# A change to a kernel

A Trainium2 kernel in Tile. Each change is traced through the code before it is run; then its result is given, and at the end why.

## The inputs

From the reference program:

~~~python
kernel_name = 'mk_decoder_preln_d1_seqx_r4_2af991'
~~~

The reference program's inputs, by name, type and shape:

~~~text
x: float32 [4, 512, 512]
ctx_2048: float32 [4, 64, 512]
L0_attn_Wq: float32 [2048, 512]
L0_attn_Wk: float32 [2048, 512]
L0_attn_Wv: float32 [2048, 512]
L0_attn_Wa: float32 [16, 512]
L0_attn_Wb: float32 [16, 512]
L0_attn_Wg: float32 [2048, 512]
L0_attn_Wo: float32 [512, 2048]
L0_attn_cw_q: float32 [2048, 4]
L0_attn_cb_q: float32 [2048]
L0_attn_cw_k: float32 [2048, 4]
L0_attn_cb_k: float32 [2048]
L0_attn_cw_v: float32 [2048, 4]
L0_attn_cb_v: float32 [2048]
L0_attn_A_log: float32 [16]
L0_attn_dt_bias: float32 [16]
L0_attn_norm_w: float32 [2048]
L0_xattn_Wq: float32 [512, 512]
L0_xattn_bq: float32 [512]
L0_xattn_Wkv: float32 [512, 1024]
L0_xattn_bkv: float32 [1024]
L0_xattn_Wp: float32 [512, 512]
L0_xattn_bp: float32 [512]
L0_ffn_ln1_w: float32 [512]
L0_ffn_ln2_w: float32 [512]
L0_ffn_wq: float32 [512, 2048]
L0_ffn_wk: float32 [512, 512]
L0_ffn_wv: float32 [512, 512]
L0_ffn_wo: float32 [2048, 512]
L0_ffn_qnorm_w: float32 [2048]
L0_ffn_knorm_w: float32 [512]
L0_ffn_router_w: float32 [512, 8]
L0_ffn_router_bias: float32 [8]
L0_ffn_wg: float32 [8, 512, 256]
L0_ffn_wu: float32 [8, 512, 256]
L0_ffn_wd: float32 [8, 256, 512]
~~~

## The kernel

This version passes the check below. Parts that the changes do not touch are left out, as marked.

~~~python
import itertools
from contextlib import ExitStack
import numpy as np
import concourse.bass as bass
import concourse.tile as tile
from concourse import mybir
from concourse._compat import with_exitstack
F32 = mybir.dt.float32
BF16 = mybir.dt.bfloat16
AF = mybir.ActivationFunctionType
ALU = mybir.AluOpType
AX = mybir.AxisListType
PSUM = bass.MemoryType.PSUM
DRAM = bass.MemoryType.DRAM
P = 128
B, S, D = 4, 512, 512
NT = B * S // P
TB = S // P
KD = D // P
H1 = 16
HG = 2
NHG = H1 // HG
VD = H1 * P
M = 256
H2, HD2 = 16, 32
MAGIC = 1.5 * 2.0**23
LN255 = float(np.log(255.0))
H3, KV3, RD = 16, 4, 64
# ... lines 29 to 35 stand in the diff
    r, c = np.arange(P)[:, None], np.arange(P)[None, :]
    t[:, C_ID] = r == c
    ta[:, C_UP] = r <= c
    ta[:, C_LO] = r > c
# ... lines 40 to 46 stand in the diff
    cos, sin = np.cos(ang), np.sin(ang)
    rope = np.concatenate([cos, cos, -sin, sin], axis=1).reshape(TB, P, P)
    t[:, C_ROPE : C_ROPE + TB] = rope.transpose(1, 0, 2)
    t[:, C_RANK, :NE] = np.arange(NE, 0, -1)
    t[:, C_RANK, NE : 2 * NE] = np.arange(NE) * B * S
# ... lines 52 to 55 left out
    n = NE * (B * S + P) // P
    rows = np.zeros((P, n, 2), np.float32)
    rows[:, :, 0] = B * S + (np.arange(P * n) % P).reshape(P, n)
    t[:, C_LIST:].reshape(P, -1)[:, : 2 * n] = rows.reshape(P, 2 * n)
    return ta, t
def row(ap, shape):
    return ap.partition_broadcast(shape[0])
@with_exitstack
def decoder(ctx: ExitStack, tc: tile.TileContext, a: dict, out: bass.AP):
# ... lines 65 to 67 left out
    const = ctx.enter_context(tc.tile_pool(name="const", bufs=1))
    tab = const.tile([P, C_LIST, P], F32, name="tab")
    nc.scalar.dma_start(tab[:, C_ID, :], a["tables"][:, C_ID, :])
    ident = tab[:, C_ID, :]
    ident_i = const.tile([P, P], BF16, name="ident_i")
    nc.vector.tensor_copy(ident_i, ident)
    x_sv = const.tile([P, KD], F32, name="x_sv")
    mhalf = const.tile([P, 64], F32, name="mhalf")
    nc.vector.memset(mhalf, -0.5)
    def over(ap, n):
        return ap.unsqueeze(1).to_broadcast([P, n, ap.shape[1]])
    def along(ap, n):
# ... lines 80 to 86 stand in the diff
        n = src.shape[1]
        mv = pool.tile([P, 4, 2], F32, name="ln_mv")
        for i in range(n):
            st = pool.tile([P, 6], F32, name="ln_st")
            nc.vector.bn_stats(st, src[:, i, :])
            nc.vector.bn_aggr(mv[:, i, :], st)
# ... lines 93 to 95 left out
        for i in range(n):
            nc.vector.tensor_scalar(dst[:, i, :], src[:, i, :], mv[:, i, 0:1], rs[:, i : i + 1], ALU.subtract, ALU.mult)
    def chain(*gs):
        for g in gs:
            yield from g
    steps = {"first_o": 3, "cross": 30, "qkv": 12, "rest_of": 4, "route": 10, "load": 26}
    steps.update((f"attention{c}", n) for c, n in enumerate((37, 41, 53, 57)))
    def weave(*streams):
        todo = []
        for n, stream in enumerate(streams):
            stream = list(stream)
            todo.append([stream[0][0], n, 0, stream])
        while todo:
            t = min(todo, key=lambda t: t[:2])
            _, length, g, kind = t[3][0]
# ... lines 111 to 123 left out
        for _ in range(n):
            yield
    def run(*gs):
        for g in gs:
            for _ in g:
                pass
# ... lines 130 to 132 left out
    def turns(*gs):
        gs = [(g, n) for g, n in gs if g is not None]
        while gs:
# ... lines 136 to 139 left out
            gs = left
            yield
    dram = ctx.enter_context(tc.tile_pool(name="dram", bufs=1, space=DRAM))
# ... lines 143 to 146 left out
    def transposed(src, pool, name, bufs=2):
        kind, eye = (F32, ident) if src.dtype == F32 else (BF16, ident_i)
        tp = p_b.tile([P, KD, P], kind, name="pb")
        for kd in range(KD):
# ... lines 151 to 154 left out
    def levels(dst, src, s, n, width, pool, by=1.0):
# ... lines 156 to 166 left out
    x_kT_d, x_val_d = dram.tile([P, 3, KD, M], BF16, name="x_kT_d"), dram.tile([P, 2, D], BF16, name="x_val_d")
    ao = ctx.enter_context(tc.tile_pool(name="a_o", bufs=2))
# ... lines 169 to 182 left out
        pq = p_b.tile([P, D], F32, name="pb")
        for kd in range(KD):
# ... lines 185 to 195 left out
    def back(i):
# ... lines 197 to 199 left out
        def scores(g0, r0, out):
            ps = [p_b.tile([P, 2, M], F32, name="pb") for _ in range(2)]
# ... lines 202 to 224 left out
            tp = p_b.tile([P, 2, 2, 2, P], BF16, name="pb")
# ... lines 226 to 233 left out
        def weighted(g0, eTs):
            both_ = wz.tile([P, 2, 2, P], F32, name="x_by", bufs=1)
            wide, by = both_[:, 0], both_[:, 1]
# ... lines 237 to 239 left out
            ts = p_b.tile([P, 2, P], F32, name="pb")
# ... lines 241 to 243 left out
            pa = p_b.tile([P, 2, P], F32, name="pb")
# ... lines 245 to 252 left out
        for u in range(5):
# ... lines 254 to 263 left out
            if u > 0:
                yield from turned(es.pop(0), eTs)
            if u in (2, 4):
                yield from weighted(u - 2, eTs)
                eTs.clear()
        pw = p_b.tile([P, D], F32, name="pb")
        for kd in range(KD):
            nc.tensor.matmul(pw, aT[:, kd, :], wpj[:, kd, :], start=kd == 0, stop=kd == KD - 1)
# ... lines 272 to 277 left out
    with ExitStack() as st:
        keep = st.enter_context(tc.tile_pool(name="a_keep", bufs=1))
        seq = st.enter_context(tc.tile_pool(name="a_seq", bufs=2))
        live = st.enter_context(tc.tile_pool(name="a_live", bufs=6))
        w2 = st.enter_context(tc.tile_pool(name="a_2", bufs=2))
        small = st.enter_context(tc.tile_pool(name="a_small", bufs=4))
        second = st.enter_context(ExitStack())
        s2 = second.enter_context(tc.tile_pool(name="a_s2", bufs=1))
# ... lines 286 to 296 stand in the diff
        cb = pp[:, 192:240].rearrange("p (m h) -> p m h", m=3)
        nw = pp[:, 240:256]
        wab = keep.tile([P, KD, 32], F32, name="wab")
        nc.scalar.dma_start(wab, a["a_wab"])
        fold = keep.tile([P, 32], F32, name="fold")
        dtb = keep.tile([P, H1], F32, name="dtb")
        nc.scalar.dma_start(dtb, row(a["a_dt"], [P, H1]))
        alog = keep.tile([P, H1], F32, name="alog")
        nc.scalar.dma_start(alog, row(a["a_alog"], [P, H1]))
        CH = 129 * P
        BLK = 32 * P + 32
        SLOTS = 3
        at_d = [dram.tile([HG * TB, CH], F32, name=f"at_d{n}") for n in range(SLOTS)]
# ... lines 310 to 315 stand in the diff
            for t in inv_d:
                for d in t:
                    nc.sync.dma_start(d.rearrange("c (p x) -> p c x", p=P), over(zero, HG * TB))
        NB, CG = HG * TB * 4, 32 // GRP
        elim = [s2.tile([2 * GRP * NB] + s, F32, name=n) for n, s in (("iA", [32, 32]), ("iT", [32, CG]), ("iW", [(16 // GRP + 1) * 16]))]
        Yd = [keep.tile([P, TB, 64], F32, name=f"Y{n}") for n in range(2)]
# ... lines 322 to 328 left out
        def chunks(t):
            return t.rearrange("p c j -> p (c j)")
        def scale(dst, src, by, p):
            for c in range(TB):
                nc.scalar.activation(dst[:, c, :], src[:, c, :], AF.Identity, scale=by[:, p * TB + c : p * TB + c + 1])
        def behind(engine):
            return tc.issue_after(next(i for i in reversed(nc.cur_bb.bb.instructions) if i.engine == engine))
        for n in range(3):
            nc.vector.tensor_tensor(fold, ident[:, 0:32] if n == 0 else fold, ident[:, (n + 1) * 32 : (n + 2) * 32], ALU.add)
        seqs = {}
        def prologue(b):
            x = []
            def load(c):
                t = ao.tile([P, D], F32, name="xa", bufs=4) if b == 0 and c > 1 else ao.tile([P, D], F32, name="x_in", bufs=2)
                nc.sync.dma_start(t, x_t[:, b * TB + c, :])
                x.append(t)
            for c in range(TB if b == 0 else 2):
                load(c)
# ... lines 347 to 349 left out
            for g in norms_of[: TB if b == 0 else 1]:
                next(g)
            if b:
                yield
            for c in range(TB):
                t = x[c]
                run(norms_of[c])
                if b:
                    yield
                    if c + 1 < TB:
# ... lines 360 to 366 stand in the diff
                    nc.tensor.transpose(tp[:, kd, :], t[:, kd * P : (kd + 1) * P], ident)
                nc.scalar.copy(xnT[:, :, c * P : (c + 1) * P], tp)
                if b > 0 and c + 2 < TB:
                    load(c + 2)
                    norms_of.append(layernorm(x[c + 2].unsqueeze(1), x[c + 2].unsqueeze(1), small))
                yield
            parts = p_b.tile([P, S], F32, name="pb")
            for kd in range(KD):
                nc.tensor.matmul(parts[kd * 32 : (kd + 1) * 32, :], wab[:, kd, :], xnT[:, kd, :], start=True, stop=True)
            quarters = w2.tile([P, S], F32, name="cv", bufs=5)
            nc.scalar.copy(quarters, parts)
            yield
# ... lines 379 to 385 stand in the diff
            nc.vector.scalar_tensor_tensor(y, g_a, -1.0, g_a, ALU.mult, ALU.min)
            nc.scalar.activation(y, y, AF.Exp)
            yield
            nc.vector.tensor_scalar(w, y, 2.0, None, ALU.add)
# ... lines 390 to 399 left out
            nc.vector.scalar_tensor_tensor(y, g_a, 0.0, y, ALU.max, ALU.add)
            nc.vector.scalar_tensor_tensor(y, y, -1.0, along(alog, TB), ALU.mult, ALU.mult)
            nc.vector.tensor_scalar(lg, y, -200.0, None, ALU.max)
            yield
            lgf = lg.rearrange("p h i -> p (h i)")
            pg = p_b.tile([P, 3, H1 * TB], F32, name="pb")
            for n, m in enumerate((C_UP, C_LO, C_ONE)):
# ... lines 407 to 413 left out
            nc.vector.tensor_scalar(z, z, MAGIC, MAGIC, ALU.add, ALU.subtract)
# ... lines 415 to 422 left out
            n2 = small.tile([P, H1, TB], mybir.dt.int32, name="n2", bufs=1)
# ... lines 424 to 427 left out
            tp = p_b.tile([H1 * TB, 2, P], F32, name="pb")
            nc.tensor.transpose(tp[:, 0, :], w.rearrange("p h i -> p (h i)"), ident)
            nc.tensor.transpose(tp[:, 1, :], gam.rearrange("p h i -> p (h i)"), ident)
            gr = w2.tile([P, TB * 64], F32, name="Y6").rearrange("p (n t) -> p n t", n=2)[0 : H1 * TB]
            nc.scalar.copy(gr, tp)
            nc.gpsimd.memset(gr[:, 0, 0:1], 0.0)
            for n in range(2):
# ... lines 435 to 448 stand in the diff
            pj = p_b.tile([P, S], F32, name="pb")
            for kd in range(KD):
                nc.tensor.matmul(pj, wt[:, kd, p * P : (p + 1) * P], xnT[:, kd, :], start=kd == 0, stop=kd == KD - 1)
                if kd == 1:
                    yield
            if m == 3:
                nc.scalar.activation(dst, pj, AF.Silu)
                yield
                return
            ac = w2.tile([P, S], F32, name="cv", bufs=5)
            nc.scalar.activation(ac, pj, AF.Identity, bias=cb[:, m, h : h + 1], scale=cw[:, m, h, 3:4])
            yield
            for j in range(1, 4):
                nc.vector.scalar_tensor_tensor(ac[:, j:], pj[:, : S - j], cw[:, m, h, 3 - j : 4 - j], ac[:, j:], ALU.mult, ALU.add)
                if j == 2:
                    yield
            nc.scalar.activation(ac if dst is None else dst, ac, AF.Silu)
            return ac
        keys, pairs = {}, {}
# ... lines 468 to 488 stand in the diff
                    nc.tensor.transpose(tp[:, c, :], kT[p][:, c * P : (c + 1) * P], ident)
                t = s1.tile([P, TB, P], F32, name="ktok")
                nc.scalar.copy(t, tp)
                kt.append(t)
                for c in range(TB):
                    nc.scalar.activation(tp[:, c, :], tp[:, c, :], AF.Square, accum_out=ss[:, p * TB + c : p * TB + c + 1])
                yield
            rk, ee, ke = (small.tile([P, HG * TB], F32, name=n, bufs=2) for n in ("rk", "ee", "ke"))
            nr = small.tile([P, HG * TB], F32, name="nr", bufs=4)
# ... lines 498 to 500 left out
            nc.gpsimd.tensor_tensor(ee, rk, rk, ALU.mult)
            nc.gpsimd.tensor_tensor(ee, ee, flat(beta), ALU.mult)
            nc.gpsimd.tensor_tensor(ke, ee, flat(gend), ALU.mult)
            nc.gpsimd.tensor_tensor(nr, ss, rk, ALU.mult)
# ... lines 505 to 511 stand in the diff
            for p in range(HG):
                scale(em[p], em[p], ee, p)
                pk = p_b.tile([P, TB, P], F32, name="pb")
                for c in range(TB):
                    k_ = kT[p][:, c * P : (c + 1) * P]
                    nc.tensor.matmul(pk[:, c, :], k_, k_, start=True, stop=True)
                at = live.tile([P, TB, P], F32, name="at", bufs=4)
                ats.append(at)
                nc.vector.scalar_tensor_tensor(at, pk, -1.0, em[p], ALU.mult, ALU.mult)
                nc.sync.dma_start(squares(at_d[m % SLOTS][p * TB : (p + 1) * TB]), at)
# ... lines 522 to 558 stand in the diff
                    nc.tensor.matmul(pss[c * 32 : (c + 1) * 32, p, :], tab_a[:, C_ONE, 0:32], sq[p][:, c * P : (c + 1) * P], start=True, stop=True)
            sr = small.tile([P, HG, P], F32, name="sr", bufs=1)
            nc.scalar.copy(sr, pss)
            rq = small.tile([P, HG * TB], F32, name="rq", bufs=2)
            for p in range(HG):
                nc.sync.dma_start(rq[p * P // HG : (p + 1) * P // HG, :], sr[:, p, :].rearrange("(c x) (n k) -> x c n k", x=32, k=HG * TB)[0])
            yield
            product(1)
# ... lines 567 to 573 stand in the diff
            A, T, W = (t[m % 2 * nb : (m % 2 + 1) * nb] for t in elim)
            nc.sync.dma_start(T.rearrange("p t j -> p (t j)"), a["a_tables"][0:nb, C_INV:N_TAB_A, :].rearrange("p a b -> p (a b)"))
            for g in range(GRP):
                nc.sync.dma_start(A[g * NB : (g + 1) * NB], blocks(at_d[m % SLOTS]))
            inverses[m] = (A, T, W, ats)
        def stage2_inverse(m):
            nb = GRP * NB
            A, T, W, ats = inverses.pop(m)
            eng = nc.vector if m < 2 else nc.gpsimd
            for i in range(31):
                n, w = 31 - i, i // GRP + 1
                u = W[:, : n * w].rearrange("p (a b) -> p a b", a=n)
                eng.tensor_tensor(u, A[:, i, i + 1 :].unsqueeze(2).to_broadcast([nb, n, w]), T[:, i, :w].unsqueeze(1).to_broadcast([nb, n, w]), ALU.mult)
                eng.tensor_tensor(T[:, i + 1 :, :w], T[:, i + 1 :, :w], u, ALU.add)
                yield i
            dT, dX = inv_d[m % 2]
            with behind(mybir.EngineType.SP):
                for g in range(GRP):
                    nc.sync.dma_start(blocks(dT)[:, :, g * CG : (g + 1) * CG], T[g * NB : (g + 1) * NB])
                eng.tensor_copy(A[:, 0:CG, :], T.rearrange("p t j -> p j t"))
                for g in range(GRP):
                    nc.sync.dma_start(blocks(dX).rearrange("n (c g) t -> n g c t", g=GRP)[:, g], A[g * NB : (g + 1) * NB, 0:CG, :])
            yield 31
            t = w2.tile([P, HG * TB, P], F32, name="T", bufs=1)
            x = w2.tile([P, HG * TB, P], F32, name="X", bufs=2)
# ... lines 599 to 604 left out
        def inversions(m, turn):
            n, loaded, left = 0, 0, True
            while left or turn:
                for _ in range(1 if m else 1 + n % 2):
                    left = left and next(begun[m + 1], None) is not None
                n += 1
                loaded += m + 2 in inverses
                if turn and loaded > 4:
                    next(begun.setdefault(m + 2, stage2_inverse(m + 2)), None)
                yield
            begun.setdefault(m + 2, stage2_inverse(m + 2))
# ... lines 616 to 643 stand in the diff
        def grouped(t):
            return t.rearrange("p c (b k g) -> p (c b) g k", g=GRP, k=CG)
        def plain(t, by):
            return t.rearrange("p c (b x y) -> p (c b) x y", x=32 // by, y=by)
        def odd(t):
            return t.rearrange("p (b o j) -> p b o j", o=2, j=32)[:, :, 1, :]
        outs = {}
        def stage3(m):
            b, hg = divmod(m, NHG)
            xnT, beta, gam, ngam, gend, gall = seqs[b]
            kT, kd_, qg, pt, _, _ = keys.pop(m)
            Ts, Xs, ats = joined.pop(m)
            v_, gs = pairs.pop(m)
# ... lines 657 to 659 left out
            py = p_b.tile([P, TB, 32], F32, name="pb")
# ... lines 661 to 668 left out
            px = p_b.tile([P, TB, 96], F32, name="pb")
# ... lines 670 to 680 left out
            py = p_b.tile([P, TB, 64], F32, name="pb")
# ... lines 682 to 684 left out
            for p in range(HG):
                y = w2.tile([P, TB, 64], F32, name="Y6")
                nc.scalar.copy(plain(y[64:128], GRP), natural(py[half[1 - p]]))
                Y6.append(y)
            yield
            px = p_b.tile([P, TB, 64], F32, name="pb")
# ... lines 691 to 693 left out
            for p in range(HG):
                nc.scalar.copy(Xs[p][0:64, :, 64:128], px[half[p]])
            yield
            t = w2.tile([P, HG, S], F32, name="rrow", bufs=1)
            nc.sync.dma_start(chunks(t), r_d[m % SLOTS].rearrange("c t -> (c t)").partition_broadcast(P))
# ... lines 699 to 701 left out
            for c in range(TB):
                cs = slice(c * P, (c + 1) * P)
                rs = []
                for p in range(HG):
                    h = hg * HG + p
# ... lines 707 to 713 stand in the diff
                    rs.append(r)
                if c:
# ... lines 716 to 722 stand in the diff
                    us.append(u)
                yield
                nst = list(st_)
# ... lines 726 to 732 stand in the diff
                            nc.scalar.copy(s_, pn)
                        else:
                            nc.vector.scalar_tensor_tensor(s_, st_[p], gall[:, h, c : c + 1], pn, ALU.mult, ALU.add)
                        nst[p] = s_
                for p in range(HG):
                    nc.tensor.matmul(po[p][:, c, :], us[p], pt[p][:, c, :], start=True, stop=c == 0)
                    if c > 0:
                        nc.tensor.matmul(po[p][:, c, :], st_[p], qg[p][:, cs], start=False, stop=True)
                st_ = nst
                if 0 < c <= HG:
                    nc.gpsimd.tensor_tensor(gs[c - 1], gs[c - 1], rb[c - 1], ALU.mult)
                yield
            og = []
            if hg == 0:
                sums[b] = ao.tile([P, S], F32, name="acc", bufs=1)
            for p in range(HG):
                o_ = ao.tile([P, S], F32, name="og", bufs=2)
                nc.vector.scalar_tensor_tensor(o_, chunks(po[p]), nw[:, hg * HG + p : hg * HG + p + 1], gs[p], ALU.mult, ALU.mult)
                og.append(o_)
            for p in range(HG):
                sq = w2.tile([P, S], F32, name="cv", bufs=5)
# ... lines 754 to 761 left out
        def output(m):
            b, hg = divmod(m, NHG)
            og = outs.pop(m)
            wot = ao.tile([P, HG, D], F32, name="wot", bufs=2)
            nc.sync.dma_start(wot, a["a_wo"][hg])
            xs = []
            def load(c):
                xs.append(ao.tile([P, D], F32, name="x_in", bufs=2))
                (nc.gpsimd if m == NP - 1 else nc.sync).dma_start(xs[c], x_t[:, b * TB + c, :])
# ... lines 771 to 774 left out
                pw = p_b.tile([P, D], F32, name="pb")
# ... lines 776 to 783 left out
            if hg == NHG - 1:
                yield from idle(2)
                pq = p_b.tile([P, TB], F32, name="pb")
# ... lines 787 to 792 left out
                for c in range(TB):
                    if c == 2:
                        yield from idle(2)
                    xr = xa[c]
                    nc.vector.scalar_tensor_tensor(xr, xr, rs[:, c : c + 1], xs[c], ALU.mult, ALU.add)
                    if c + 2 < TB:
                        load(c + 2)
                    (nc.gpsimd if m == NP - 1 else nc.sync).dma_start(x1d[b * TB + c], xr)
                    yield
        def prepare():
            ctx_ = [ao.tile([P, D], F32, name="og", bufs=2) for _ in range(2)]
# ... lines 804 to 810 stand in the diff
            for kd in range(KD):
                nc.sync.dma_start(wv[kd // 2][:, kd % 2, :], a["b_wkv"][kd * P : (kd + 1) * P, D : 2 * D])
            temp = lambda: ao.tile([P, D], F32, name="xa", bufs=4)
            bk, bv = temp(), small.tile([P, KD], F32, name="x_bv", bufs=1)
            nc.sync.dma_start(bk, row(a["b_bk"], [P, D]))
            nc.sync.dma_start(bv, a["b_bv"])
            yield
            t = w2.tile([P, HG, S], F32, name="rrow", bufs=1)
            ctxT = [t[:, kt, :].rearrange("p (c k) -> p c k", c=KD) for kt in range(2)]
            for kt in range(2):
                tp = p_b.tile([P, KD, P], F32, name="pb")
                for kd in range(KD):
                    nc.tensor.transpose(tp[:, kd, :], ctx_[kt][:, kd * P : (kd + 1) * P], ident)
                nc.scalar.copy(ctxT[kt], tp)
                yield
            for kt in range(2):
                pk = p_b.tile([P, D], F32, name="pb")
                for kd in range(KD):
                    nc.tensor.matmul(pk, ctxT[kt][:, kd, :], wk[kd], start=kd == 0, stop=kd == KD - 1)
                k = temp()
                nc.vector.tensor_tensor(k, pk, bk, ALU.add)
# ... lines 832 to 837 left out
                tp = p_b.tile([P, KD, P], F32, name="pb")
# ... lines 839 to 846 left out
                nc.vector.tensor_tensor(low, t, pieces[:, 1, :], ALU.subtract)
                yield
                for j, piece in enumerate((pieces[:, 0, :], pieces[:, 1, :], low)):
                    nc.sync.dma_start(x_kT_d[:, j, :, kt * P : (kt + 1) * P], piece.rearrange("p (c k) -> p c k", c=KD))
            for c in range(KD):
                pv = p_b.tile([P, 2, P], F32, name="pb")
                for kt in range(2):
                    for kd in range(KD):
                        nc.tensor.matmul(pv[:, kt, :], wv[kd // 2][:, kd % 2, c * P : (c + 1) * P], ctxT[kt][:, kd, :], start=kd == 0, stop=kd == KD - 1)
                both_ = temp()
                v, vi = both_[:, 0:M], both_[:, M:].bitcast(BF16)[:, 0:M]
                nc.vector.tensor_scalar(v, chunks(pv), bv[:, c : c + 1], None, ALU.add)
                yield
                levels(vi, v, x_sv[:, c : c + 1], 1, M, small)
                yield
                tp = p_b.tile([P, 2, P], BF16, name="pb")
                for kt in range(2):
                    nc.tensor.transpose(tp[:, kt, :], vi[:, kt * P : (kt + 1) * P], ident_i)
                t = temp().bitcast(BF16)[:, 0:M]
                nc.scalar.copy(t, chunks(tp))
                yield
# ... lines 868 to 874 stand in the diff
        nc.sync.dma_start(tab[:, C_ID + 1 :, :], a["tables"][:, C_ID + 1 : C_LIST, :])
        nc.scalar.activation(alog, alog, AF.Exp)
        run(itertools.islice(start, TB + 1))
        pair0 = stage1(0)
        run(turns((start, 1), (itertools.islice(pair0, 2 * HG * 2), 1)))
# ... lines 880 to 885 stand in the diff
                first.close()
                x_keep = top.enter_context(tc.tile_pool(name="x_keep", bufs=1, side="right", reuse_waits="tile"))
# ... lines 888 to 901 stand in the diff
                x_val = v_keep.tile([P, 2, D], BF16, name="x_val")
                nc.sync.dma_start(x_val, x_val_d)
                wz = top.enter_context(tc.tile_pool(name="b_v", bufs=2, side="right", reuse_waits="tile"))
                seam = chain(turns((fronts_of, 1), (back(0), 1)), back(1))
                rest.append((within(seam, turn), 2))
            if m + 2 < NP:
                if (m + 2) % NHG == 0:
                    assert (m + 2) // NHG in seqs
                rest.append((stage1(m + 2), 2))
            if m + 1 < NP:
                rest.append((stage2_values(m + 1), 1))
                rest.append((inversions(m, turn), 2))
            if (m + 4) % NHG == 0 and (m + 4) // NHG < B:
                coming = prologue((m + 4) // NHG)
                rest.append((within(coming, turn), 1))
            elif (m + 3) % NHG == 0 and (m + 3) // NHG < B:
                rest.append((coming, 1))
            if m:
                rest.append((chain(idle(1), output(m - 1)), 1))
            rest = turns(*rest)
            for _ in stage3(m):
                next(rest, None)
            turn.clear()
            run(rest)
    CAP = B * S
    LISTS = NE * CAP + NE * P
    lists = dram.tile([LISTS, 2], F32, name="lists")
    nc.sync.dma_start(lists.rearrange("(p n) c -> p (n c)", p=P), a["tables"][:, C_LIST:N_TAB, :].rearrange("p a b -> p (a b)")[:, 0 : LISTS // P * 2])
    hd = dram.tile([CAP + P, D], F32, name="hd")
    acc = dram.tile([CAP + P, D], F32, name="acc")
    with ExitStack() as st:
        keep = st.enter_context(tc.tile_pool(name="b_keep", bufs=1, reuse_waits="tile"))
        small = st.enter_context(tc.tile_pool(name="b_small", bufs=4, reuse_waits="tile"))
        p_b = st.enter_context(tc.tile_pool(name="b_pb", bufs=6, space=PSUM, reuse_waits="tile"))
        p_1 = st.enter_context(tc.tile_pool(name="b_p1", bufs=1, space=PSUM, reuse_waits="tile"))
        wa = st.enter_context(tc.tile_pool(name="b_a", bufs=2, reuse_waits="tile"))
        mid = st.enter_context(ExitStack())
        wq_ = mid.enter_context(tc.tile_pool(name="b_q", bufs=2, reuse_waits="tile"))
        ln1 = rows(wq_, "ln1", "c_ln1", D)
        qw, kw = rows(wq_, "qw", "c_qn", H3 * P), rows(wq_, "kw", "c_kn", KV3 * P)
        ln2, rb = rows(keep, "ln2", "d_ln2", D), rows(keep, "rb", "d_rb", NE)
        rw = keep.tile([P, KD, NE], F32, name="rw")
        nc.sync.dma_start(rw, a["d_rw"].rearrange("(k p) e -> p k e", p=P))
        SC2 = 1.0 / P
        def rms(src, n, junk):
            ss = small.tile([P, 1], F32, name="rms_s")
            nc.scalar.activation(junk, src, AF.Square, accum_out=ss)
# ... lines 949 to 951 left out
        def rope(t, n, c):
            u = t.rearrange("p (h d) -> p h d", h=n)
            ang = tab[:, C_ROPE + c, :]
            t1 = wq_.tile([P, 4, RD], F32, name="rope_c")
# ... lines 956 to 978 left out
        RING = TB + 2
        kT = wa.tile([P, KV3, RING, P], F32, name="kT", bufs=1)
# ... lines 981 to 999 left out
        for _ in range(4):
# ... lines 1001 to 1009 left out
        def qkv(i):
# ... lines 1011 to 1013 left out
                pj = p_b.tile([P, D], F32, name="pb")
# ... lines 1015 to 1022 left out
                tp = p_b.tile([P, 4, P], F32, name="pb")
# ... lines 1024 to 1028 left out
            pk = project()
# ... lines 1030 to 1038 left out
            sq = small.tile([P, 4], F32, name="sq")
            before = None
            qT = []
            for g in range(4):
# ... lines 1043 to 1048 left out
                if before is not None:
                    qT.append(wa.tile([P, 4, P], F32, name="qT", bufs=6))
# ... lines 1051 to 1053 left out
            rq = small.tile([P, 1], F32, name="rq")
# ... lines 1055 to 1057 left out
            qT.append(wa.tile([P, 4, P], F32, name="qT", bufs=6))
# ... lines 1059 to 1061 left out
        def scores(i, g, out):
# ... lines 1063 to 1068 left out
            qT, rq = qs[i]
# ... lines 1070 to 1073 left out
            for n in range(0, 4, both):
                ps = p_b.tile([P, both, S // both], F32, name="pb")
# ... lines 1076 to 1090 left out
        def attention(i):
# ... lines 1092 to 1094 left out
            def values(g, e):
                po = p_1.tile([P, 4, P], F32, name="po")
                for k, val in enumerate(vals):
                    tp = p_b.tile([P, 4, P], F32, name="pb")
# ... lines 1099 to 1104 left out
                oTs.append(wa.tile([P, 4, P], F32, name="oT"))
# ... lines 1106 to 1163 left out
            pl = p_b.tile([P, NE], F32, name="pb")
# ... lines 1165 to 1186 left out
            pl = p_b.tile([P, n + 1, NE], F32, name="pb")
# ... lines 1188 to 1252 left out
            at = small.tile([P, 1], mybir.dt.int32, name="at", bufs=1)
# ... lines 1254 to 1272 left out
            pe = p_b.tile([P, 2, n], F32, name="pb")
# ... lines 1274 to 1284 left out
        def load_experts():
# ... lines 1286 to 1289 left out
            we = st.enter_context(tc.tile_pool(name="d_w", bufs=1, reuse_waits="tile"))
# ... lines 1291 to 1303 left out
        Q, X, W = 1.36, 3.1, 1.03
# ... lines 1305 to 1340 left out
        def expert_of(b):
            if b == -EARLY or b >= 0 and b % 11 == 0:
                who, n, m = (ahead[2], 0, EARLY) if b < 0 else (later[2], b, 11)
                _, vs = nc.values_load_multi_w_load_instructions(
# ... lines 1345 to 1356 left out
            tp = p_b.tile([P, KD, P], F32, name="pb")
# ... lines 1358 to 1364 left out
            pg = p_b.tile([P, 2, NI], F32, name="pb")
# ... lines 1366 to 1373 left out
            tp = p_b.tile([P, NI // P, P], F32, name="pb")
# ... lines 1375 to 1416 left out
def _layouts(i):
    def A(v):
        return np.ascontiguousarray(np.asarray(v))
    ta, t = _tables()
# ... lines 1421 to 1426 left out
    cw = np.stack([A(i[f"L0_attn_cw_{c}"]) for c in "qkv"]).reshape(3, H1, P, 4)
    cb = np.stack([A(i[f"L0_attn_cb_{c}"]) for c in "qkv"]).reshape(3, H1, P)
# ... lines 1429 to 1459 left out
~~~

## The check

Each version is built for the chip and then run in the instruction-level simulator with its race detector on. The run must end, and the outputs must be finite and agree with the reference within bounds. A version can fail by a data race, a semaphore race, a deadlock, NaN or inf, wrong values, a read of memory that it has not written, or a refusal by the build. The simulator fills memory that was never written with NaN and refuses most reads of bytes that still belong to an earlier tile. Tile gives a tile its slot at its first write; tiles of one tag take their slots in the order in which the code first writes them, while other ready work may be reordered; a deadlock over slots is found when the kernel is built.

## Change 1, to the kernel above

~~~diff
--- before.py
+++ after.py
@@ -29,7 +29,7 @@
 NE, NI = 8, 256
 MASKED = -3.0e38
 GRP = 2
-C_UP, C_LO, C_ONE, C_ID4, C_INV, N_TAB_A = 0, 1, 2, 3, 7, 7 + 8 // GRP
+C_UP, C_LO, C_ONE, C_INV, N_TAB_A = 0, 1, 2, 3, 3 + 8 // GRP
 C_ID, C_CAUSAL, C_ROPE, C_RANK, C_BEFORE, C_ONES, C_LIST, N_TAB = 0, 1, 2, 6, 7, 8, 9, 12
 def _tables():
     ta, t = np.zeros((P, N_TAB_A, P), np.float32), np.zeros((P, N_TAB, P), np.float32)
@@ -40,7 +40,6 @@
     ta[:, C_ONE] = 1.0
     eye = np.eye(32, dtype=np.float32).reshape(32, 32 // GRP, GRP).transpose(2, 0, 1)
     ta[: GRP * 32, C_INV : C_INV + 8 // GRP] = eye.repeat(32, axis=0).reshape(GRP * 32, 8 // GRP, P)
-    ta[:, C_ID4 : C_ID4 + 4] = (r == c)[:, None, :]
     t[:, C_CAUSAL] = np.where(c <= r, 0.0, MASKED)
     inv = (np.float32(1.0) / np.float32(1e6) ** (np.arange(0, RD, 2, dtype=np.float32) / np.float32(RD))).astype(np.float32)
     ang = (np.arange(S, dtype=np.float32)[:, None] * inv[None, :]).astype(np.float32)
@@ -80,7 +79,7 @@
         return ap.unsqueeze(2).to_broadcast([P, ap.shape[1], n])
     def rsqrt(dst, src, pool, add=0.0, mul=1.0):
         n = src.shape[1]
-        t = pool.tile([P, 64], F32, name="rsq")
+        t = pool.tile([P, 4], F32, name="rsq")
         nc.vector.tensor_scalar(t[:, :n], src, mul, add, ALU.mult, ALU.add)
         nc.gpsimd.tensor_tensor(dst, t[:, :n], mhalf[:, :n], ALU.pow)
     def layernorm(dst, src, pool):
@@ -286,11 +285,13 @@
         first = st.enter_context(ExitStack())
         s1 = first.enter_context(tc.tile_pool(name="a_s1", bufs=2))
         p_b = st.enter_context(tc.tile_pool(name="a_pb", bufs=4, space=PSUM))
-        p_s = st.enter_context(tc.tile_pool(name="a_ps", bufs=2, space=PSUM))
+        p_s = st.enter_context(tc.tile_pool(name="a_ps", bufs=1, space=PSUM))
         p_o = st.enter_context(tc.tile_pool(name="a_po", bufs=1, space=PSUM))
+        quarter_, half_ = p_s.tile([P, 4, P], F32, name="ps"), p_s.tile([P, 2, 2 * P], F32, name="ph")
+        quarter = itertools.cycle([quarter_[:, n, :] for n in range(4)])
+        half_of = itertools.cycle([half_[:, n, :] for n in range(2)])
         tab_a = keep.tile([P, C_INV, P], F32, name="tab_a")
         nc.scalar.dma_start(tab_a, a["a_tables"][:, 0:C_INV, :])
-        id4 = tab_a[:, C_ID4 : C_ID4 + 4, :].rearrange("p a b -> p (a b)")
         pp = keep.tile([P, 256], F32, name="pp")
         nc.scalar.dma_start(pp, a["a_chan"])
         cw = pp[:, 0:192].rearrange("p (m h j) -> p m h j", m=3, h=H1)
@@ -310,6 +311,7 @@
         inv_d = [[dram.tile([HG * TB, CH], F32, name=f"{k}_d{n}") for k in "tx"] for n in range(2)]
         g_d = dram.tile([B, 2, H1 * TB, P], F32, name="g_d")
         r_d = [dram.tile([HG * TB, P], F32, name=f"r_d{n}") for n in range(SLOTS)]
+        seven_d = dram.tile([NHG, 4, P, 7 * 2 * P], F32, name="seven_d")
         def clear():
             zero = ao.tile([P, S], F32, name="og", bufs=2)[:, 0 : CH // P]
             nc.gpsimd.memset(zero, 0.0)
@@ -360,7 +362,7 @@
                         next(norms_of[c + 1])
                     yield
                 if c == 0:
-                    xnT = s2.tile([P, KD, S], F32, name="xnT", bufs=2)
+                    xnT = (s2 if b % 2 else s1).tile([P, KD, S], F32, name="xnT", bufs=1)
                     seqs[b] = [xnT]
                 tp = p_b.tile([P, KD, P], F32, name="pb")
                 for kd in range(KD):
@@ -379,7 +381,8 @@
             pab = p_b.tile([P, TB, 32], F32, name="pb")
             for c in range(TB):
                 nc.tensor.matmul(pab[:, c, :], quarters[:, c * P : (c + 1) * P], fold, start=True, stop=True)
-            g_a, lg, beta, gam, ngam, gend, gall = (seq.tile([P, H1, TB], F32, name=n) for n in ("g_a", "lg", "beta", "gam", "ngam", "gend", "gall"))
+            g_a, lg = (seq.tile([P, H1, TB], F32, name=n, bufs=1) for n in ("g_a", "lg"))
+            beta, gam, ngam, gend, gall = (seq.tile([P, H1, TB], F32, name=n) for n in ("beta", "gam", "ngam", "gend", "gall"))
             nc.scalar.activation(beta, pab[:, :, 16:32].rearrange("p i h -> p h i"), AF.Sigmoid)
             nc.vector.tensor_tensor(g_a, pab[:, :, 0:16].rearrange("p i h -> p h i"), along(dtb, TB), ALU.add)
             y, z, w = (small.tile([P, H1, TB], F32, name=n, bufs=1) for n in ("sp_y", "sp_z", "sp_w"))
@@ -435,14 +438,132 @@
                 nc.sync.dma_start(g_d[b, n], gr[:, n, :])
             seqs[b] += [beta, gam, ngam, gend, gall]
             yield
+            if b:
+                yield from differences(b, xnT[:, 0:2, S // 2 :])
         sums = {}
-        weights = {}
-        def load_weights(m, *what, by=nc.sync):
-            for n in what:
-                if m < B * NHG:
-                    t = (s1 if n < 2 else s2).tile([P, KD, HG * P], F32, name=f"w{n}", bufs=1)
-                    by.dma_start(t, a["a_w"][m % NHG][:, n])
-                    weights[m, n] = t
+        moving = {}
+        def differences(b, t1):
+            xnT = seqs[b][0]
+            t = (s2 if b % 2 else s1).tile([P, 3, 2, S // 2], F32, name="xd", bufs=1)
+            b11, b12, b21, b22 = (xnT[:, 2 * k : 2 * k + 2, n * S // 2 : (n + 1) * S // 2] for k in range(2) for n in range(2))
+            for dst, x, y in ((t[:, 1], b22, b12), (t1, b12, b11), (t[:, 0], b22, t1), (t[:, 2], b21, t[:, 0])):
+                nc.gpsimd.tensor_tensor(dst, x, y, ALU.subtract)
+                yield
+            moving[b] = (b11, b21, t1, t[:, 2], t[:, 0], t[:, 1], b22)
+        weights, made = {}, set()
+        order = [(0, 1), (0, 0), (1, 1), (0, 2), (1, 0), (0, 3)]
+        for m in range(B * NHG):
+            order += [(m + 2, 1), (m + 1, 2), (m + 2, 0), (m + 1, 3)]
+        order = [u for u in order if u[0] < B * NHG]
+        stages = {"load": 0, "combine": 0, "keep": 0}
+        fresh = {}
+        def is_plain(m, n):
+            return m < (2 if n < 2 else 1)
+        def load(by=nc.sync):
+            if stages["load"] < len(order):
+                m, n = order[stages["load"]]
+                t = s2.tile([P, 7, 2, P], F32, name="w", bufs=3)
+                w = a["a_w"][m % NHG][:, n]
+                if is_plain(m, n):
+                    t = t.rearrange("p a b c -> p (a b c)")[:, 0 : KD * HG * P].rearrange("p (k c) -> p k c", k=KD)
+                    by.dma_start(t, w)
+                elif (m % NHG, n) in made:
+                    by.dma_start(t.rearrange("p a b c -> p (a b c)"), seven_d[m % NHG, n])
+                else:
+                    made.add((m % NHG, n))
+                    fresh[m, n] = t
+                    for p in range(HG):
+                        by.dma_start(t[:, 2 * p : 2 * p + 2].rearrange("p a b c -> p (a b) c"), w[:, :, p * P : (p + 1) * P])
+                weights[m, n] = t
+            stages["load"] += 1
+        def combine(eng):
+            u = order[stages["combine"]] if stages["combine"] < len(order) else None
+            if u in fresh:
+                a11, a12, s1_, a22, s2_, s3_, s4_ = (fresh[u][:, n] for n in range(7))
+                for dst, x, y, op in ((s3_, a11, s1_, ALU.subtract), (s1_, s1_, a22, ALU.add), (s2_, s1_, a11, ALU.subtract), (s4_, a12, s2_, ALU.subtract)):
+                    eng.tensor_tensor(dst, x, y, op)
+            stages["combine"] += 1
+        def keep_them():
+            u = order[stages["keep"]] if stages["keep"] < len(order) else None
+            if u in fresh:
+                nc.sync.dma_start(seven_d[u[0] % NHG, u[1]], fresh.pop(u).rearrange("p a b c -> p (a b c)"))
+            stages["keep"] += 1
+        def used(m, n):
+            i = order.index((m, n))
+            assert stages == {"load": i + 3, "combine": i + 2, "keep": i + 1}, (m, n, stages)
+            keep_them()
+            combine(nc.gpsimd if m < 3 else nc.vector)
+            load()
+        def seven(b, n, wt, dst):
+            x = moving[b]
+            A = p_b.tile([P, 2, S // 2], F32, name="pb")
+            C = next(half_of)
+            U, D_ = A[:, 0], A[:, 1]
+            def product(ps, k, v, fresh=True):
+                for kd in range(2):
+                    nc.tensor.matmul(ps, wt[:, k, kd, :], x[v][:, kd, :], start=fresh and kd == 0, stop=kd == 1)
+            def plus(o, l, r):
+                nc.vector.tensor_tensor(o, l, r, ALU.add)
+            c11, c12 = dst[0][:, 0 : S // 2], dst[0][:, S // 2 :]
+            c21, c22 = dst[1][:, 0 : S // 2], dst[1][:, S // 2 :]
+            product(U, 0, 0)
+            product(C, 2, 2)
+            nc.scalar.copy(c21, U)
+            yield
+            product(D_, 4, 4)
+            product(U, 1, 1, False)
+            plus(c12, c21, D_)
+            nc.scalar.copy(c11, U)
+            yield
+            product(D_, 5, 5)
+            plus(c21, c12, D_)
+            plus(c22, c21, C)
+            yield
+            product(U, 3, 3)
+            product(C, 6, 6, False)
+            plus(c21, c21, U)
+            plus(c12, c12, C)
+            yield
+        def convs(m, n, dst, between=None):
+            b, hg = divmod(m, NHG)
+            wt = weights.pop((m, n))
+            res = []
+            if is_plain(m, n):
+                for p in range(HG):
+                    if n == 3:
+                        dst.append(w2.tile([P, S], F32, name="gs", bufs=3))
+                    c = conv(b, hg, p, n, wt, None if n == 2 else dst[p])
+                    yield from itertools.islice(c, 2)
+                    if p and between:
+                        between()
+                    res.append((yield from c))
+                    if n < 3:
+                        yield
+                used(m, n)
+                return res
+            if n == 3:
+                tmp = [w2.tile([P, S], F32, name="cv", bufs=5) for _ in range(HG)]
+                yield from seven(b, n, wt, tmp)
+                used(m, n)
+                for p in range(HG):
+                    dst.append(w2.tile([P, S], F32, name="gs", bufs=3))
+                    nc.scalar.activation(dst[p], tmp[p], AF.Silu)
+                yield
+                return dst
+            yield from seven(b, n, wt, dst)
+            used(m, n)
+            for p in range(HG):
+                h = hg * HG + p
+                ac = w2.tile([P, S], F32, name="cv", bufs=5)
+                nc.scalar.activation(ac, dst[p], AF.Identity, bias=cb[:, n, h : h + 1], scale=cw[:, n, h, 3:4])
+                for j in range(1, 4):
+                    nc.vector.scalar_tensor_tensor(ac[:, j:], dst[p][:, : S - j], cw[:, n, h, 3 - j : 4 - j], ac[:, j:], ALU.mult, ALU.add)
+                yield
+                res.append(ac)
+            for p in range(HG):
+                nc.scalar.activation(res[p] if n == 2 else dst[p], res[p], AF.Silu)
+            yield
+            return res
         def conv(b, hg, p, m, wt, dst):
             h = hg * HG + p
             xnT = seqs[b][0]
@@ -468,21 +589,15 @@
         def stage1(m):
             b, hg = divmod(m, NHG)
             hh = slice(hg * HG, (hg + 1) * HG)
-            wk, wq = weights.pop((m, 1)), weights.pop((m, 0))
             def rows(n):
-                t = s1.tile([P, HG, S], F32, name=f"row{n}", bufs=1)
+                t = s1.tile([P, HG, S], F32, name="row", bufs=1)
                 nc.sync.dma_start(chunks(t), g_d[b, n, hg * HG * TB : (hg + 1) * HG * TB].rearrange("c t -> (c t)").partition_broadcast(P))
                 return [t[:, p, :] for p in range(HG)]
-            kT, kt = [], []
+            kT, kt = [live.tile([P, S], F32, name="kT") for _ in range(HG)], []
             ss = small.tile([P, HG * TB], F32, name="ss", bufs=2)
-            for p in range(HG):
-                t = live.tile([P, S], F32, name="kT")
-                yield from conv(b, hg, p, 1, wk, t)
-                kT.append(t)
-                yield
+            yield from convs(m, 1, kT)
             xnT, beta, gam, ngam, gend, gall = seqs[b]
             gb = rows(0)
-            load_weights(m + 1, 1)
             for p in range(HG):
                 tp = p_b.tile([P, TB, P], F32, name="pb")
                 for c in range(TB):
@@ -505,7 +620,8 @@
             em = []
             for p in range(HG):
                 e = s1.tile([P, TB, P], F32, name="em")
-                nc.vector.tensor_tensor_scan(chunks(e), gb[p], id4, 0.0, ALU.mult, ALU.add)
+                for c in range(TB):
+                    nc.vector.tensor_tensor_scan(e[:, c, :], gb[p][:, c * P : (c + 1) * P], ident, 0.0, ALU.mult, ALU.add)
                 em.append(e)
                 yield
             ats = []
@@ -522,37 +638,32 @@
                 yield
             load_blocks(m, ats)
             mb = rows(1)
-            qh, qg, pt, sq, kd_ = [], [], [], [], []
+            pt, sq, kd_ = [], [], []
+            qh = [live.tile([P, S], F32, name="qg", bufs=6) for _ in range(HG)]
+            def square(p):
+                t = w2.tile([P, S], F32, name="cv", bufs=5)
+                nc.scalar.activation(t, qh[p], AF.Square)
+                sq.append(t)
             def product(p):
                 pq = p_b.tile([P, TB, P], F32, name="pb")
                 for c in range(TB):
                     cs = slice(c * P, (c + 1) * P)
                     nc.tensor.matmul(pq[:, c, :], kT[p][:, cs], qh[p][:, cs], start=True, stop=True)
-                t = live.tile([P, TB, P], F32, name="pt", bufs=6)
+                t = live.tile([P, TB, P], F32, name="pt", bufs=5)
                 nc.vector.tensor_tensor(t, pq, em[p], ALU.mult)
                 pt.append(t)
+                nc.gpsimd.tensor_tensor(qh[p], qh[p], mb[p], ALU.mult)
             def decayed(p):
                 t = live.tile([P, TB, P], F32, name="kdec", bufs=4)
                 scale(t, kt[p], ke, p)
                 kd_.append(t)
-            for p in range(HG):
-                q = s1.tile([P, S], F32, name="qh")
-                c = conv(b, hg, p, 0, wq, q)
-                yield from itertools.islice(c, 2)
-                if p:
-                    product(0)
-                yield from c
-                qh.append(q)
-                g = live.tile([P, S], F32, name="qg", bufs=6)
-                nc.gpsimd.tensor_tensor(g, q, mb[p], ALU.mult)
-                qg.append(g)
-                t = w2.tile([P, S], F32, name="cv", bufs=5)
-                nc.scalar.activation(t, q, AF.Square)
-                sq.append(t)
-                yield
-            load_weights(m + 1, 0)
+            yield from convs(m, 0, qh)
+            square(0)
+            square(1)
+            yield
+            product(0)
+            yield
             decayed(0)
-            yield
             pss = p_b.tile([P, HG, P], F32, name="pb")
             for p in range(HG):
                 for c in range(TB):
@@ -567,7 +678,7 @@
             yield
             decayed(1)
             yield
-            keys[m] = (kT, kd_, qg, pt, nr, rq)
+            keys[m] = (kT, kd_, qh, pt, nr, rq)
         inverses, begun, joined = {}, {}, {}
         def load_blocks(m, ats):
             nb = GRP * NB
@@ -616,28 +727,20 @@
         def stage2_values(m):
             b, hg = divmod(m, NHG)
             nr, rq = keys[m][4:]
-            wv, wg = weights.pop((m, 2)), weights.pop((m, 3))
-            v_, gs = [], []
+            v_ = [w2.tile([P, TB, P], F32, name="vn", bufs=4) for _ in range(HG)]
+            ts = yield from convs(m, 2, [chunks(v) for v in v_])
             for p in range(HG):
-                t = yield from conv(b, hg, p, 2, wv, None)
-                yield
                 tp = p_b.tile([P, TB, P], F32, name="pb")
                 for c in range(TB):
-                    nc.tensor.transpose(tp[:, c, :], t[:, c * P : (c + 1) * P], ident)
-                v = w2.tile([P, TB, P], F32, name="vn", bufs=4)
-                nc.vector.tensor_tensor(v, tp, along(nr[:, p * TB : (p + 1) * TB], P), ALU.mult)
-                v_.append(v)
+                    nc.tensor.transpose(tp[:, c, :], ts[p][:, c * P : (c + 1) * P], ident)
+                nc.vector.tensor_tensor(v_[p], tp, along(nr[:, p * TB : (p + 1) * TB], P), ALU.mult)
                 if p == 0:
                     nc.gpsimd.tensor_scalar(rq, rq, 1e-24, None, ALU.max)
                     nc.gpsimd.tensor_tensor(rq, rq, mhalf[:, 0 : HG * TB], ALU.pow)
                     nc.sync.dma_start(r_d[m % SLOTS].rearrange("c t -> (c t)").rearrange("(n k) -> n k", k=HG * TB), rq)
                 yield
-            load_weights(m + 1, 2)
-            for p in range(HG):
-                g = w2.tile([P, S], F32, name="gs", bufs=3)
-                yield from conv(b, hg, p, 3, wg, g)
-                gs.append(g)
-            load_weights(m + 1, 3)
+            gs = []
+            yield from convs(m, 3, gs)
             pairs[m] = (v_, gs)
         def natural(t):
             return t.rearrange("p c (b g k) -> p (c b) k g", g=GRP, k=CG)
@@ -707,7 +810,7 @@
                     if c == 0:
                         rs.append(v_[p][:, 0, :])
                         continue
-                    pk = p_s.tile([P, P], F32, name="ps")
+                    pk = next(quarter)
                     nc.tensor.matmul(pk, kT[p][:, cs], st_[p], start=True, stop=True)
                     r = small.tile([P, P], F32, name="r", bufs=3)
                     nc.vector.scalar_tensor_tensor(r, pk, ngam[:, h, c : c + 1], v_[p][:, c, :], ALU.mult, ALU.add)
@@ -716,7 +819,7 @@
                     yield
                 us = []
                 for p in range(HG):
-                    pu = p_s.tile([P, P], F32, name="ps")
+                    pu = next(quarter)
                     nc.tensor.matmul(pu, Xs[p][:, c, :], rs[p], start=True, stop=True)
                     u = small.tile([P, P], F32, name="u", bufs=4)
                     nc.scalar.copy(u, pu)
@@ -726,7 +829,7 @@
                 for p in range(HG):
                     h = hg * HG + p
                     if c < TB - 1:
-                        pn = p_s.tile([P, P], F32, name="ps")
+                        pn = next(quarter)
                         nc.tensor.matmul(pn, kd_[p][:, c, :], us[p], start=True, stop=True)
                         s_ = small.tile([P, P], F32, name="state", bufs=4)
                         if c == 0:
@@ -804,7 +907,7 @@
             for kt in range(2):
                 nc.sync.dma_start(ctx_[kt], a["ctx"][kt * P : (kt + 1) * P])
             wk = [live.tile([P, S], F32, name="qg", bufs=6) for _ in range(2)]
-            wk += [chunks(live.tile([P, TB, P], F32, name="pt", bufs=6)) for _ in range(2)]
+            wk += [chunks(live.tile([P, TB, P], F32, name="pt", bufs=5)) for _ in range(2)]
             for kd in range(KD):
                 nc.sync.dma_start(wk[kd], a["b_wkv"][kd * P : (kd + 1) * P, 0:D])
             wv = [ao.tile([P, HG, D], F32, name="wot", bufs=2) for _ in range(2)]
@@ -868,7 +971,11 @@
                 nc.sync.dma_start(x_val_d[:, :, c * P : (c + 1) * P], t.rearrange("p (k c) -> p k c", k=2))
         st.enter_context(tc.manual_schedule(engines={mybir.EngineType.Pool, mybir.EngineType.DVE, mybir.EngineType.Activation}))
         NP = B * NHG
-        load_weights(0, 1, 0, 2, 3, by=nc.scalar)
+        for _ in range(3):
+            load(nc.scalar)
+        for _ in range(2):
+            combine(nc.vector)
+        keep_them()
         start = prologue(0)
         next(start)
         clear()
@@ -880,6 +987,7 @@
         run(itertools.islice(pair0, 3 * HG + 1))
         run(turns((stage2_inverse(0), 2), (chain(pair0, turns((stage1(1), 2), (stage2_values(0), 1))), 1), (prepare(), 1)))
         begun[1] = stage2_inverse(1)
+        run(differences(0, s2.tile([P, KD, S], F32, name="xnT", bufs=1)[:, 0:2, 0 : S // 2]))
         for m in range(NP):
             rest, turn = [], [0]
             if m == NP - 2:
@@ -888,14 +996,14 @@
                 wq = x_keep.tile([P, KD, D], F32, name="wq")
                 nc.sync.dma_start(wq, a["b_wq"].rearrange("(k p) c -> p k c", p=P))
                 bq = rows(x_keep, "bq", "b_bq", D)
-                x_kT = x_keep.tile([P, 3, KD, M], BF16, name="x_kT")
-                nc.sync.dma_start(x_kT, x_kT_d)
                 wx = top.enter_context(tc.tile_pool(name="b_x", bufs=2, side="right", reuse_waits="tile"))
                 fronts_of = chain(idle(2), front(0), front(1))
                 rest.append((within(fronts_of, turn), 1))
             if m == NP - 1:
                 second.close()
                 v_keep = top.enter_context(tc.tile_pool(name="v_keep", bufs=1, side="right", reuse_waits="tile"))
+                x_kT = v_keep.tile([P, 3, KD, M], BF16, name="x_kT")
+                nc.sync.dma_start(x_kT, x_kT_d)
                 wpj = v_keep.tile([P, KD, D], F32, name="wpj")
                 nc.sync.dma_start(wpj, a["b_wp"].rearrange("(k p) c -> p k c", p=P))
                 bp = rows(v_keep, "bp", "b_bp", D)
~~~

### Trace

1. Hunks in diff order.
- C_ID4 dropped; `tab_a` becomes [P,3,P].
- `rsq` narrows from 64 to 4 columns.
- `p_s` goes to bufs=1 with two permanent tiles: `ps` as four quarters, `ph` as two halves.
- `seven_d` is added in DRAM.
- `xnT` moves to `(s2 if b % 2 else s1)`, bufs=1.
- `g_a` and `lg` drop to bufs=1.
- `prologue` ends with `differences` for b>0.
- New: `differences`, `load`, `combine`, `keep_them`, `used`, `seven`, `convs`.
- `stage1`: `row` shares one tag, the scan runs per chunk with `ident`, and `mb` is multiplied into `qh` in place.
- `stage2_values` goes through `convs`.
- `stage3` takes quarters of one bank.
- `pt` goes to bufs=5, and the opening loads change.
- `differences(0, ...)` takes an `s2` tile named `xnT`.
- `x_kT` moves to `v_keep`.

2. Table and scan. `C_INV` becomes 3 and `N_TAB_A` 7; `tab_a` covers 0:3. `id4` was the identity four times and `ident` is one identity. Does a scan from 0.0 over each 128 columns give what the long scan gave: is the state carried across chunks elsewhere? The long scan would carry `state * gb` into the next chunk's column 0. The lines building `gr` are partly left out, but `gr[:, 0, 0:1]` is column 0 of the row for each (h, chunk), so every chunk starts with factor 0. The two agree.

3. `rsq` at 4 columns. `layernorm` needs n of at most 4. The lines that make `rk` from `ss` (8 columns) are left out; nothing is concluded there.

4. Weight staging. Initially load=3, combine=2, keep=1, so `used` on order[0] asserts 3, 2, 1 and leaves 4, 3, 2. Is `used` called in list order? In a middle trip, `stage1(m+2)` steps twice per turn and `stage2_values(m+1)` once. `seven` yields four times, so (m+2,1) is used about turn 3 and (m+1,2) about turn 5. By the printed yields, (m+2,0) comes at about step 18 (turn 9 or a little later with left-out yields), and (m+1,3) about turn 14. That is the listed order. The slot that `load` refills is order[i]'s, whose matmuls are already written. `seven_d` is stored before its next read eight m later. This closes.

5. `combine` arithmetic. After the two DMAs, t0=A11, t1=A12, t2=A21, t3=A22. s3_=A11-A21 goes to t5; s1_=A21+A22 in place; s2_=s1_-A11 in t4; s4_=A12-s2_ in t6. Slots 4, 5 and 6 are written before being read. SBUF operands on GpSimd or VectorE are legal.

6. `differences`, in place for b>0: t[:,1]=b22-b12, then t1=b12-b11 over b12, t[:,0]=b22-t1, t[:,2]=b21-t[:,0]. b12 is not read afterwards. For b=0 the tile is separate, since plain convolutions still used xnT of b=0.

7. `seven` in PSUM. `A` is [P,2,256] F32, 2048 bytes, one bank; U and D_ are its halves. Sequence: `product(U, 0, 0)` starts; `product(D_, 4, 4)` starts; `product(U, 1, 1, False)` should add. Does U still hold its written bits? The Trainium skill's PSUM page says a matmul with first_mm clears the bits over the whole 2 KiB bank on the written quadrants. The D_ start therefore clears U's bits, and the first matmul of `product(U, 1, 1, False)` overwrites. `c11` becomes A12·B21 without A11·B11. On the chip that is finite and wrong. `C` has the same exposure: `product(C, 2, 2)` and `product(C, 6, 6, False)` are yields apart, and another `seven` may start in the other half of `ph` between them. This fault appears only if a build exists to run.

8. `quarter` in `stage3`. Each pk, pu and pn is a single start-and-stop matmul, so bit clearing does no harm, and same-bank accesses by two engines are serialized by Tile within a tensor. Four quarters cycle, with each reader ordered ahead of the next writer. No fault.

9. `xnT` slots. b=0 and b=2 use `s1`; b=1 and b=3 use `s2`, one slot each. Before the loop, `differences(0, s2.tile([P, KD, S], F32, name="xnT", bufs=1)...)` writes the `s2` slot, and `moving[0][2]` is that tile. Who reads it last? `product(C, 2, 2)` reads `x[2]` in every `seven` with b=0. The last are (7,2) and (7,3): `is_plain(7, n)` is false, and `stage2_values(m + 1)` reaches 7 at m=6.

10. When does b=1 need that slot? `(m + 4) % NHG == 0` holds at m=4, so `prologue(1)` begins there. At m=5, `(m + 3) % NHG == 0` appends `coming`, and `run(rest)` exhausts it. `prologue(1)` allocates `xnT` from `s2`, same tag, bufs=1, and first writes it with `nc.scalar.copy(xnT[:, :, c * P : (c + 1) * P], tp)`. That copy stands by the end of m=5; the last reads of the old tile stand at m=6.

11. Can the m=6 reads run before the copy? `manual_schedule` names Activation, so the copy holds its place in the ScalarE stream. It waits for the old tile's release, which needs the (7,2) and (7,3) matmuls. The one of them that reads the old tile, `product(C, 2, 2)`, writes a half of `ph`, and Tile orders it behind the earlier accesses to that bank. Earlier in that order stand VectorE reads of `C` by other `seven` calls, whose other inputs come from ScalarE copies behind the stalled one, so `product(C, 2, 2)` of (7,2) cannot run. The copy waits for the matmul and the matmul for the copy. In the old code `bufs=2` gave b=0 and b=1 separate slots.

12. Do other b repeat this? b=2 takes `s1` during m=12 and 13, after b=0 ended at m=6; b=3 takes `s2` during m=20 and 21, after b=1 ended at m=14. Only the extra b=0 tile collides.

13. Space: the larger changes are `w` at 21 KiB, `xd` at 12 KiB and a few removals; the pool totals are not printed, so no sum can be formed.

14. Weighing. The slot cycle of steps 9 to 11 holds on every schedule and is found while building. The lost partial sum of step 7 is equally certain on the chip's rule but needs a run. The forecast is a deadlock at build; the fault of step 7 would remain should the cycle somehow be resolved.

Verdict before the run: it deadlocks (chance of passing: 4 in 100).

### Result

The version deadlocked.

~~~text
DeadlockException: Deadlock detected!
Tile x_in_3490 (needed by I-3491, InstDMACopy from kernel.py::345) is waiting for a slot of tag 'x_in' (without tag= or offset=, a tile's tag is its name) of pool 'a_o' (bufs=2); all of that tag's slots are held by x_in_3239, x_in_3241.
Tile wot_2732 (needed by I-2733, InstDMACopy from kernel.py::869) is waiting for a slot of tag 'wot' (without tag= or offset=, a tile's tag is its name) of pool 'a_o' (bufs=2); all of that tag's slots are held by wot_1628, wot_2182.
Tile rrow_1720 (needed by I-1721, InstDMACopy from kernel.py::801) is waiting for a slot of tag 'rrow' (without tag= or offset=, a tile's tag is its name) of pool 'a_2' (bufs=1); all of that tag's slots are held by rrow_1151.
Tile w_1506 (needed by I-1507, InstDMACopy from kernel.py::476) is waiting for a slot of tag 'w' (without tag= or offset=, a tile's tag is its name) of pool 'a_s2' (bufs=3); all of that tag's slots are held by w_1090, w_1192, w_1334.
Tile pt_1463 (needed by I-1464, InstTensorTensor from kernel.py::653) is waiting for a slot of tag 'pt' (without tag= or offset=, a tile's tag is its name) of pool 'a_live' (bufs=5); all of that tag's slots are held by pt_1404, pt_543, pt_596, pt_917, pt_948.
Tile pb_1575 (needed by I-1576, InstMatmult from kernel.py::504) is waiting for a slot of tag 'pb' (without tag= or offset=, a tile's tag is its name) of pool 'a_pb' (bufs=4); all of that tag's slots are held by pb_1373, pb_1458, pb_1537, pb_1561.
Tile row_1833 (needed by I-1834, InstDMACopy from kernel.py::594) is waiting for a slot of tag 'row' (without tag= or offset=, a tile's tag is its name) of pool 'a_s1' (bufs=1); all of that tag's slots are held by row_1692.
If the tiles on a line above must be live at the same time, raise bufs= for their tag or give some of them another tag.
  line 1565, in kernel: nc = _program(arrays)
  line 1559, in _program: with tile.TileContext(nc) as tc:
~~~

## Why change 1 failed

Another version passed the same check. Against the failing version (the hunks that bear on the fault; 6 others are left out):

~~~diff
--- before.py
+++ after.py
@@ -496,33 +493,32 @@
             load()
         def seven(b, n, wt, dst):
             x = moving[b]
-            A = p_b.tile([P, 2, S // 2], F32, name="pb")
-            C = next(half_of)
-            U, D_ = A[:, 0], A[:, 1]
-            def product(ps, k, v, fresh=True):
-                for kd in range(2):
-                    nc.tensor.matmul(ps, wt[:, k, kd, :], x[v][:, kd, :], start=fresh and kd == 0, stop=kd == 1)
-            def plus(o, l, r):
-                nc.vector.tensor_tensor(o, l, r, ALU.add)
+            def products(*ns):
+                ps = p_b.tile([P, 2, S // 2], F32, name="pb")
+                for k, n in enumerate(ns):
+                    for kd in range(2):
+                        nc.tensor.matmul(ps[:, k], wt[:, n, kd, :], x[n][:, kd, :], start=kd == 0, stop=kd == 1)
+                return ps[:, 0], ps[:, 1]
+            def plus(o, l, r, eng=nc.vector):
+                eng.tensor_tensor(o, l, r, ALU.add)
             c11, c12 = dst[0][:, 0 : S // 2], dst[0][:, S // 2 :]
             c21, c22 = dst[1][:, 0 : S // 2], dst[1][:, S // 2 :]
-            product(U, 0, 0)
-            product(C, 2, 2)
-            nc.scalar.copy(c21, U)
-            yield
-            product(D_, 4, 4)
-            product(U, 1, 1, False)
-            plus(c12, c21, D_)
-            nc.scalar.copy(c11, U)
-            yield
-            product(D_, 5, 5)
-            plus(c21, c12, D_)
-            plus(c22, c21, C)
-            yield
-            product(U, 3, 3)
-            product(C, 6, 6, False)
-            plus(c21, c21, U)
-            plus(c12, c12, C)
+            l, r = products(0, 4)
+            nc.scalar.copy(c11, l)
+            plus(c12, c11, r)
+            yield
+            l, r = products(5, 2)
+            nc.scalar.copy(c22, r)
+            plus(c21, c12, l)
+            plus(c12, c12, c22, nc.gpsimd)
+            plus(c22, c21, c22, nc.gpsimd)
+            yield
+            l, last_ = products(1, 3)
+            plus(c11, c11, l)
+            yield
+            l, _ = products(6)
+            plus(c21, c21, last_)
+            plus(c12, c12, l)
             yield
         def convs(m, n, dst, between=None):
             b, hg = divmod(m, NHG)
@@ -585,7 +581,7 @@
                     yield
             nc.scalar.activation(ac if dst is None else dst, ac, AF.Silu)
             return ac
-        keys, pairs = {}, {}
+        keys, pairs, busy = {}, {}, []
         def stage1(m):
             b, hg = divmod(m, NHG)
             hh = slice(hg * HG, (hg + 1) * HG)
@@ -674,6 +670,8 @@
             for p in range(HG):
                 nc.sync.dma_start(rq[p * P // HG : (p + 1) * P // HG, :], sr[:, p, :].rearrange("(c x) (n k) -> x c n k", x=32, k=HG * TB)[0])
             yield
+            while busy:
+                yield
             product(1)
             yield
             decayed(1)
@@ -1027,10 +1024,17 @@
             if m:
                 rest.append((chain(idle(1), output(m - 1)), 1))
             rest = turns(*rest)
+            busy.append(m)
             for _ in stage3(m):
                 next(rest, None)
+            busy.clear()
             turn.clear()
             run(rest)
+            if m == 0:
+                b11, b21, _, *others = moving[0]
+                t1 = seqs[0][0][:, 0:2, S // 2 :]
+                nc.gpsimd.tensor_tensor(t1, t1, b11, ALU.subtract)
+                moving[0] = (b11, b21, t1, *others)
     CAP = B * S
     LISTS = NE * CAP + NE * P
     lists = dram.tile([LISTS, 2], F32, name="lists")
~~~

The rule is in the message: all five slots of tag `pt` (bufs=5) are held when a sixth live tile, `pt_1463`, needs one for an InstTensorTensor, the `nc.vector.tensor_tensor(t, pq, em[p], ALU.mult)` of `product`. Each `stage1` makes two `pt` tiles. While `stage3(0)` is being written, `stage1(2)` advances beside it, so three pairs are live: 2 + 2 + 2 = 6. By their order and spacing the holders are likely `stage1(0)` (pt_543, pt_596), `stage1(1)` (pt_917, pt_948) and `product(0)` of `stage1(2)` (pt_1404).

A slot returns only after the last `nc.tensor.matmul(po[p][:, c, :], us[p], pt[p][:, c, :], ...)` of `stage3(0)`. That needs `us`, hence `r`, a VectorE instruction. `manual_schedule` lists DVE, so later `r` instructions stand behind the stalled product: a cycle. The passing kernel had `bufs=6`. The other tags named are likely held up behind it.

The repair keeps five slots and adds `while busy: yield` before `product(1)`, with `busy.append(m)` before `stage3(m)` and `busy.clear()` after it. The sixth tile is then written after the last read of the first pair, a cure.

On a chip. The build stops while the instructions are being ordered, so no program exists and nothing reaches a chip.

The trace in hindsight. The outcome was reached by another cause. Step 1 notes "`pt` goes to bufs=5", but no step counts the tag: six tiles for five slots, already at m=0. The deciding steps 9 to 11 rest on `xnT`, which the message does not name; that cycle would come at m=4 and 5. By the code it is likely a second one, not run. The passing version lacks it: after m=0 it rebuilds `moving[0]` with `t1` inside `seqs[0][0]`. Step 7's lost sum follows from the PSUM page, not run; the passing `seven` accumulates only inside one product, so lacks it. Step 14 ranks the `xnT` cycle first, where the `pt` cycle comes earlier. Step 3 left the 8-column `rk` case open, because its lines are not printed. Step 6 gives the plain convolutions of b=0 as the reason for the separate tile, but all of them are written before `differences(0, ...)`. The result settles neither second fault.

To carry over. When a change lowers `bufs` of a tag, count the tiles of it live at once across interleaved stages, and check whether the instruction freeing a slot stands behind the one waiting for it on an engine kept in code order.
